# A change to a kernel

A Trainium2 kernel in raw Bass. Each change is traced through the code before it is run; then its result is given, and at the end why.

## The inputs

The reference program's inputs, by name, type and shape:

~~~text
L0_attn_x: float32 [16, 1024, 256]
L0_attn_log_A: float32 [256, 32]
L0_attn_B_w: float32 [32, 256]
L0_attn_B_b: float32 [32]
L0_attn_C_w: float32 [32, 256]
L0_attn_C_b: float32 [32]
L0_attn_D_skip: float32 [256]
L0_attn_dt_w: float32 [256, 256]
L0_attn_dt_b: float32 [256]
L0_ffn_wg: float32 [256, 8]
L0_ffn_w1: float32 [8, 256, 1024]
L0_ffn_b1: float32 [8, 1024]
L0_ffn_w2: float32 [8, 1024, 256]
L0_ffn_b2: float32 [8, 256]
~~~

## The kernel

This version passes the check below. Parts that the changes do not touch are left out, as marked.

~~~python
from contextlib import ExitStack
import concourse.bass as bass
from concourse import mybir
ALU = mybir.AluOpType
ACT = mybir.ActivationFunctionType
AX = mybir.AxisListType.X
F32 = mybir.dt.float32
BF16 = mybir.dt.bfloat16
I32 = mybir.dt.int32
P = 128
EPS = 1e-5
def ssm_moe(nc, x, log_a, bc_wt, bc_b, d_skip, dt_wt, dt_b, wg, w1, b1_t, w2, b2,
            ident_d, upper_d, emin_d, iota_d, tokval_d, rsum_d, out):
    B, S, D = x.shape
    T = B * S
    N = log_a.shape[1] // 2
    R = 4
    RD = P // R
    NJ = N // R
    NQ = D // RD
    E, _, H = w1.shape
    CAP = 2 * T // E
    NT = T // P
    KD = D // P
    HALF = S // 2
    TB = HALF // P
    NG = 8
    HPB = N // NG
    STEPS = B * 2 * HPB
    SPE = STEPS // E
    SPS = 2 * HPB
    JPS = 2
    GPP = NQ // 2
    G = 4
    U = 4
    NGRP = NT // G
    HC = H // P
    SL = 2 * T // STEPS
    SJ = SL // P
    Q = S // NG
    LPE = CAP // P
    BIG = float(1 << 20)
# ... lines 43 to 49 stand in the diff
    def groups(a):
        return a.rearrange("(i j p) d -> i p j d", p=P, j=G)
    with ExitStack() as ctx:
        def sb(name, shape, dt=F32):
            return ctx.enter_context(nc.sbuf_tensor(name, shape, dt))
        def sem(name):
            return ctx.enter_context(nc.semaphore(name))
        bank = ctx.enter_context(nc.psum_tensor("bank", [P, 8, 512], F32))
        ident = sb("ident", [P, P])
# ... lines 59 to 70 left out
        wg_sb = sb("wg_sb", [P, KD, E])
# ... lines 72 to 83 left out
        mv = sb("mv", [P, 2, G, 2])
        rstd = sb("rstd", [P, 2, G])
        eps_c = sb("eps_c", [P, 1])
        b_sb = sb("b_sb", [P, 2, S])
# ... lines 88 to 90 left out
        xt_in = dt[:].rearrange("p a t -> p (a t)").rearrange("p (a j d) -> p a j d", a=U, d=D)
        xn = h[:, 0:GPP].rearrange("p a t -> p (a t)").rearrange("p (a j d) -> p a j d", a=U, d=D)
        logit, pos, oh0, oh1 = (dtx[:, i, :].rearrange("p (i e) -> p i e", e=E) for i in range(4))
# ... lines 94 to 100 left out
        e2 = hc[:, 3, HALF - NT:]
        tmp_i, tmp_i2 = (hc[:, 3, n * NT:(n + 1) * NT].bitcast(I32) for n in range(2))
        OHB = 8
        oh_c = hc[:, 4:8].bitcast(BF16).rearrange("p a t -> p (a t)").rearrange("p (s i c r) -> p s i c r", s=2, c=E * LPE, r=2)
# ... lines 105 to 111 stand in the diff
        map_g = sb("map_g", [P, E * LPE])
        slot_dst = sb("slot_dst", [P, SJ + E * LPE + SJ], I32)
        slot_tok = sb("slot_tok", [P, SJ + E * LPE + 2 * SJ], I32)
        slot_k = sb("slot_k", [P, E * LPE, 2])
# ... lines 116 to 122 stand in the diff
        za = sb("za", [P, KD, Q])
        ze = sb("ze", [P, KD, Q])
        bcv = sb("bcv", [2 * N, Q])
        gidx = sb("gidx", [P, SJ], I32)
# ... lines 127 to 130 left out
        xgt = sb("xgt", [P, KD, SL])
        ht = sb("ht", [P, HC, SL])
        o_sb = sb("o_sb", [P, 2, SJ, D])
        y_ps = bank[:, 0:2, :]
# ... lines 135 to 140 stand in the diff
        bc_ps = bank[0:2 * N, 6, KD * Q:(KD + 1) * Q]
        zl_ps = bank[:, 6, KD * Q:2 * KD * Q].rearrange("p (k t) -> p k t", k=KD)
        turn_ps = bank[:, 6, :].rearrange("p (k s) -> p k s", s=SL)
        waits_passed = sem("waits_passed")
        consts_in = sem("consts_in")
        weights_in = sem("weights_in")
        x_in = [sem(f"x_in{i}") for i in range(U)]
        stats_done = sem("stats_done")
        aggr_done = sem("aggr_done")
        std_done = sem("std_done")
# ... lines 151 to 163 stand in the diff
        pe_route = sem("pe_route")
        gate_in = sem("gate_in")
        gate_out = sem("gate_out")
        oh_ready = sem("oh_ready")
        oh_used = sem("oh_used")
        ohp_done = sem("ohp_done")
        low_ready = sem("low_ready")
        map_cleared = sem("map_cleared")
        map_ready = sem("map_ready")
        gates_ready = sem("gates_ready")
# ... lines 174 to 180 stand in the diff
        dtx_in = [sem(f"dtx_in{i}") for i in range(4)]
        dt_st = sem("dt_st")
        dtx_st = sem("dtx_st")
        b_st = sem("b_st")
# ... lines 185 to 190 left out
        fill_done = sem("fill_done")
        evac_done = sem("evac_done")
        xgt_filled = sem("xgt_filled")
        xgt_done = sem("xgt_done")
        c_ready = sem("c_ready")
        a_ready = sem("a_ready")
        u_ready = sem("u_ready")
        scan_done = sem("scan_done")
        hc_done = sem("hc_done")
        nsum_done = sem("nsum_done")
        gate_mul = sem("gate_mul")
        gate_ready = sem("gate_ready")
        yt_ready = sem("yt_ready")
        yt_turned = sem("yt_turned")
        y_evac = sem("y_evac")
        y_out = sem("y_out")
        prep_filled = sem("prep_filled")
        bcv_done = sem("bcv_done")
        v_done = sem("v_done")
        za_done = sem("za_done")
        ze_done = sem("ze_done")
        l_done = sem("l_done")
# ... lines 213 to 220 stand in the diff
        def settle(eng):
            eng.sem_inc(waits_passed, 1)
        def start_at_one(eng, *sems):
            for s in sems:
                eng.sem_inc(s, 1)
        block = ctx.enter_context(nc.Block())
        @block.sync
        def _(sp):
            start_at_one(sp, *xn_out, b_st, dt_st, dtx_st)
            x_g, xn_g = groups(xf), groups(xn_d[:, 0:D])
# ... lines 231 to 237 stand in the diff
                sp.dma_start(dst[:], src).then_inc(consts_in, 16)
            for dst, src in ((a_neg, log_a), (dtw, dt_wt.rearrange("(k p) e -> p k e", p=P)), (dtb, dt_b),
# ... lines 240 to 265 stand in the diff
            def load_w2(e):
                src = w2[bass.ds(e, 1)].rearrange("a (c p) d -> p (a c) d", p=P)
                sp.dma_start(w2_sb[:], src).then_inc(w2_in, 16)
            def load_bc(dst, sem_in, row, jj):
                first = jj // (2 * NG) % 4 * 2 * N + row + jj % NG * R
                src = bc_d[bass.ds(first, R), :].unsqueeze(0).to_broadcast([RD, R, S])
# ... lines 272 to 283 left out
            def store_bc(p, slot, q):
                sp.dma_start(bc_d[bass.ds(slot * 2 * N, 2 * N), bass.ds(q * Q, Q)], bcv[:]).then_inc(b_st, 16)
            def rows_of(t, par, q):
                return t[bass.ds(par * D, D), bass.ds(q * Q, Q)].rearrange("(k p) t -> p k t", p=P)
            def store_dt(p, par, q):
                sp.wait_ge(dt_done, p + 2)
                settle(sp)
                sp.dma_start(rows_of(dt_d, par, q), dt_n[:]).then_inc(dt_st, 16)
            def store_dtx(p, par, q):
# ... lines 293 to 300 stand in the diff
                             xf[i * rows:(i + 1) * rows].rearrange("(p r) d -> p (r d)", p=P)).then_inc(base_out, 16)
            load_w1(0)
            load_w2(0)
            with sp.Fori(0, NG) as q:
                sp.wait_ge(bcv_done, q + 1)
                settle(sp)
# ... lines 307 to 324 stand in the diff
                if gp == 0:
                    load_b(0, 0)
# ... lines 327 to 332 stand in the diff
                    bo, gh, ng = s // SPS, s // HPB % 2, s % HPB
                    b = e * (SPE // SPS) + bo
                    st = e * SPE + s
                    hf = 2 * b + gh
# ... lines 337 to 351 left out
                    def next_b(j):
                        sp.wait_ge(u_ready, st * NG + 4 * j + 3 + 2)
                        settle(sp)
                        sp.wait_ge(b_st, 16 * NG * (b + (2 if s % SPS == SPS - 1 else 1)) + 1)
                        settle(sp)
                        load_b(j, 2 * st + 2 + j)
                    def next_c(j):
                        sp.wait_ge(c_ready, 4 * st + (1 if j == 1 else 3) + 2)
# ... lines 360 to 372 stand in the diff
                    store_dt(NG + 1 + st, seq1 % 2, q1)
# ... lines 374 to 379 stand in the diff
                        next_dt(0)
                        next_dtx(3)
                    next_b(1)
                    if s == SPE - 1:
                        sp.wait_ge(fill_done, st * FS + FD)
# ... lines 385 to 405 left out
            for i in range(2):
                sp.wait_ge(b_in[i], 16 * (STEPS + 1))
                sp.wait_ge(c_in[i], 16 * (STEPS + 1))
            for gp in range(GPP):
                sp.wait_ge(dt_in[gp], 16 * (2 * B + 1))
                sp.wait_ge(dtx_in[gp], 16 * (2 * B + 1))
# ... lines 412 to 457 stand in the diff
                        src = xnt[:, bass.ds(par, 1), k, bass.ds(q * Q, Q)].rearrange("p a t -> p (a t)")
                        mm = pe.matmul(z_ps[:, g * Q:(g + 1) * Q], dtw[:, k, g * P:(g + 1) * P], src,
                                       start=(k == 0), stop=(k == KD - 1))
                return mm
            def prep_bc(par, q):
                for k in range(KD):
                    src = xnt[:, bass.ds(par, 1), k, bass.ds(q * Q, Q)].rearrange("p a t -> p (a t)")
                    mm = pe.matmul(bc_ps, bcw[:, k, :], src, start=(k == 0), stop=(k == KD - 1))
                return mm
            def prep(p, par, q):
                pe.wait_ge(dt_done, p + 1)
                prep_z(par, q)
                prep_bc(par, q).then_inc(prep_filled, 1)
            def count(k):
                pe.wait_ge(gate_in, k + 1)
                ohf = oh[k].rearrange("p i e -> p (i e)")
                for c in range(2):
# ... lines 475 to 500 stand in the diff
                        mm = turn(turn_ps[:, kk, j * P:(j + 1) * P], xg[:, buf, j, kk * P:(kk + 1) * P], True)
                mm.then_inc(xgt_filled, 1)
            def sum_states(th):
                for c in range(GPP):
                    mm = pe.matmul(y_ps[c * RD:(c + 1) * RD, th, :], rsum[:], hc[:, GPP * th + c, :],
                                   start=False, stop=True, skip_group_check=True, tile_position=(0, c * RD))
                mm.then_inc(nsum_done, 1)
            def turn_y(th):
                for tb in range(TB):
                    mm = turn(y_ps[:, th, tb * P:(tb + 1) * P], y_t[:, th, tb * P:(tb + 1) * P], True)
                mm.then_inc(yt_turned, 1)
            def add_skip(par, gh, th):
# ... lines 513 to 520 stand in the diff
            turn_slots(0)
            with pe.Fori(0, E) as e:
                for st_e in range(SPE):
                    b, s = e * (SPE // SPS) + st_e // SPS, st_e % SPS
                    st = b * SPS + s
                    gh, ng = s // HPB, s % HPB
                    hf = 2 * b + gh
                    def free(f):
                        pe.wait_ge(evac_done, st * FS + f + 1)
                        settle(pe)
                    def moe_up(f):
# ... lines 532 to 535 left out
                        for c in range(2):
                            ch = 2 * f + c
                            for kk in range(KD):
                                mm = pe.matmul(m_ps[:, c, :], w1_sb[:, kk, ch * P:(ch + 1) * P], xgt[:, kk, :],
                                               start=(kk == 0), stop=(kk == KD - 1))
                        mm.then_inc(fill_done, 1)
# ... lines 542 to 548 stand in the diff
                        pe.matmul(m_ps[:, j, :], ones[0:1, :], b2_row[:, bass.ds(e * D, D)],
                                  start=False, stop=True).then_inc(fill_done, 1)
                    def quad(i):
                        pe.wait_ge(hc_done, st * 4 + i + 2)
# ... lines 553 to 563 stand in the diff
                    def skip(th):
                        pe.wait_ge(y_evac, 2 * hf + th + 2)
                        settle(pe)
# ... lines 567 to 572 left out
                        y_turned(0)
                    prepare()
                    moe_up(3)
# ... lines 576 to 581 stand in the diff
                    if ng == 0:
                        y_turned(1)
                    moe_down(0)
# ... lines 585 to 589 left out
            for th in range(2):
                pe.wait_ge(hc_done, STEPS * 4 + th + 2)
                sum_states(th)
                pe.wait_ge(yt_ready, 2 * 2 * B + th + 1)
# ... lines 594 to 636 stand in the diff
                    ins = act.activation(zv[:, g, :], z_ps[:, g * Q:(g + 1) * Q], ACT.Identity, bias=dtb[:, g:g + 1])
                return ins
            def evac_bc(p):
                act.wait_ge(b_st, 16 * p + 1)
                return act.activation(bcv[:], bc_ps, ACT.Identity, bias=bcb[:, 0:1])
            def evac_prep(p):
                act.wait_ge(prep_filled, p + 1)
                evac_z(p).then_inc(v_done, 1)
                evac_bc(p).then_inc(bcv_done, 1)
            def softplus(p):
                act.activation(za[:], zv[:], ACT.Abs).then_inc(za_done, 1)
                act.wait_ge(za_done, p + 1)
                act.activation(ze[:], za[:], ACT.Exp, scale=-1.0).then_inc(ze_done, 1)
            def log_part(p):
                act.wait_ge(ze_done, p + 1)
                act.activation(zl_ps, ze[:], ACT.Ln, bias=1.0).then_inc(l_done, 1)
            def low_part(n, buf):
                act.wait_ge(ohp_done, n + 1)
# ... lines 655 to 675 stand in the diff
                act.wait_ge(xgt_filled, turned)
                act.activation(xgt[:], turn_ps, ACT.Copy).then_inc(xgt_done, 1)
                act.wait_ge(xgt_done, turned)
# ... lines 679 to 681 left out
            def y_up(th, gh, turned):
                act.wait_ge(yt_turned, turned)
                act.activation(y_sb[:, th * TB:(th + 1) * TB, gh * P:(gh + 1) * P],
                               y_ps[:, th, :].rearrange("p (j d) -> p j d", d=P), ACT.Copy).then_inc(y_evac, 1)
            act.wait_ge(gate_out, 2)
            act.wait_ge(zeroed, 2)
            for k in range(2):
                act.wait_ge(dt_in[k], 16)
                decay(k, k)
            slots_in(1)
            act.wait_ge(c_in[1], 16)
            act.activation(c_ps, c_sb[:, 1, 0:HALF], ACT.Copy).then_inc(c_ready, 1)
            with act.Fori(0, E) as e:
                for st_e in range(SPE):
                    b, s = e * (SPE // SPS) + st_e // SPS, st_e % SPS
                    st = b * SPS + s
                    gh, ng = s // HPB, s % HPB
                    hf = 2 * b + gh
                    p = NG + 2 + st
                    def filled(f):
                        act.wait_ge(fill_done, st * FS + f + 1)
                        settle(act)
                    def up_out(f):
                        filled(f)
                        for c in range(2):
                            ch = 2 * f + c
                            ins = act.activation(ht[:, ch, :], m_ps[:, c, :], ACT.Relu,
                                                 bias=b1_sb[:, bass.ds(e * HC + ch, 1)])
                        ins.then_inc(evac_done, 1)
                    def prep_out():
                        act.wait_ge(prep_filled, p + 1)
# ... lines 713 to 723 stand in the diff
                        if i == 0:
                            act.wait_ge(c_in[1], 16 * (st + 2))
                            act.wait_ge(dt_done, p + 2)
# ... lines 727 to 753 left out
                    for k in range(NG):
# ... lines 755 to 771 left out
                        if k == 2:
                            up_out(2)
                            if ng == 0:
                                if gh == 1:
                                    act.wait_ge(y_out, 16 * 2 * (b + 1))
                                y_up(0, 1 - gh, 2 * hf + 1)
# ... lines 778 to 783 stand in the diff
                            act.wait_ge(v_done, p + 1)
                            softplus(p)
                            c_copy(3)
# ... lines 787 to 797 left out
            act.wait_ge(hc_done, 4 * STEPS + 2)
            act.activation(c_ps, c_sb[:, 1, HALF:S], ACT.Copy).then_inc(c_ready, 1)
            act.wait_ge(y_out, 16 * 2 * B)
            for th in range(2):
                y_down(th, 4 * STEPS + th + 1 + NSUM0)
# ... lines 803 to 811 stand in the diff
                settle(pool)
                pool.tensor_tensor(dtx_n[:], dt_n[:],
                                   xnt[:, bass.ds(par, 1), :, bass.ds(q * Q, Q)].rearrange("p a k t -> p (a k) t"),
                                   ALU.mult).then_inc(prep_done, 1)
# ... lines 816 to 886 left out
            pool.wait_ge(o_scattered, 16 * SJ * (STEPS + 2))
            for th in range(2):
                pool.wait_ge(y_evac, 2 * 2 * B + th + 2)
                add_y(2 * B - 2 + th, th)
            pool.wait_ge(y_out, 16 * (2 * B + 2))
# ... lines 892 to 898 stand in the diff
                ins.then_inc(dve_seq, 1)
                dve.wait_ge(dve_seq, seq[0])
            dve.memset(eps_c[:], EPS)
# ... lines 902 to 905 left out
            def stats(par):
                for j in range(G):
                    ins = dve.bn_stats(bstat[:, j, :], xt_in[:, par, j, :])
                return ins
            def aggr(par):
# ... lines 911 to 947 stand in the diff
            for k in range(2):
                link(dve.tensor_reduce(mx[k], logit, AX, ALU.max))
                link(dve.tensor_tensor(pos, logit, per_i(mx[k]), ALU.is_equal))
# ... lines 951 to 956 left out
                dve.sem_inc(gate_in, 1)
            dve.tensor_tensor(e2, mx[1], mx[0], ALU.subtract).then_inc(gate_in, 1)
            def prep_dt(p):
                dve.wait_ge(l_done, p + 1)
                dve.wait_ge(dt_st, 16 * p + 1)
# ... lines 962 to 967 stand in the diff
                dve.wait_ge(pe_route, k + 1)
                for ee in range(E):
                    init = 0.0 if k == 0 else map_g[:, ee:ee + 1]
                    ins = dve.tensor_tensor_scan(pos[:, :, ee], ones[:, 0:NT], tot[:, :, ee], init, ALU.mult, ALU.add)
# ... lines 972 to 983 left out
                link(dve.tensor_scalar(prt[:, k, :], prt[:, k, :], 1.0 / LPE, None, ALU.mult))
                link(dve.tensor_scalar(idx[k], idx[k], float(E), float(LPE), ALU.add, ALU.mult))
                link(dve.tensor_tensor(col[:, k, :], col[:, k, :], idx[k], ALU.add))
# ... lines 987 to 992 stand in the diff
            link(dve.tensor_tensor(gates[:, :, 0], mx[1], loc[0], ALU.mult))
            link(dve.tensor_tensor(mx[0], mx[1], e2, ALU.mult))
            dve.tensor_tensor(gates[:, :, 1], mx[0], loc[1], ALU.mult).then_inc(gates_ready, 1)
# ... lines 996 to 1004 left out
            with dve.Fori(0, NG) as q:
                for o in range(OHQ):
                    g, buf = q * OHQ + o, o % 2
                    dve.wait_ge(oh_used, g + 1)
                    settle(dve)
                    dve.tensor_tensor(oh_p[:, buf], wide(iota_pair, P), pairs(prt_h, g, P), ALU.is_equal).then_inc(ohp_done, 1)
# ... lines 1011 to 1019 stand in the diff
            link(dve.tensor_tensor(map_f[:], map_f[:], map_low, ALU.add))
            link(dve.tensor_copy(tok, map_f[:]))
            dve.tensor_scalar(tok, tok, T - 1, None, ALU.bitwise_and).then_inc(map_ready, 1)
            dve.wait_ge(map_ready, 1)
# ... lines 1024 to 1029 left out
            def weigh(st, i):
                j, th = (0 if i in (2, 3) else 1), i % 2
                dve.wait_ge(c_ready, 4 * st + i + 2)
                dve.wait_ge(nsum_done, 4 * st + i - 1 + NSUM0)
                dve.wait_ge(scan_done, st * NG + (4 if j == 0 else 0) + SCAN0)
# ... lines 1035 to 1041 stand in the diff
                    dve.wait_ge(a_ready, st * NG + k + 2)
                    if k % GPP == 0:
                        dve.wait_ge(hc_done, 4 * st + (1 if k == 0 else 3))
                    dve.tensor_tensor_scan(h[:, k, :], a_ps[k % 2], u[:, k % UB, :], 0.0,
                                           ALU.mult, ALU.add).then_inc(scan_done, 1)
# ... lines 1047 to 1051 left out
def kernel(**inputs):
# ... lines 1053 to 1057 left out
    D = x.shape[2]
    N = g["L0_attn_log_A"].shape[1]
    E, H = g["L0_ffn_b1"].shape
    T = x.shape[0] * x.shape[1]
# ... lines 1062 to 1092 left out
~~~

## The check

Each version is built for the chip and then run in the instruction-level simulator with its race detector on. The run must end, and the outputs must be finite and agree with the reference within bounds. A version can fail by a data race, a semaphore race, a deadlock, NaN or inf, wrong values, a read of memory that it has not written, or a refusal by the build. The simulator fills memory that was never written with NaN and refuses most reads of bytes that still belong to an earlier tile.

## Change 1, to the kernel above

~~~diff
--- before.py
+++ after.py
@@ -43,7 +43,6 @@
     xf = x.rearrange("b s d -> (b s) d")
     outf = out.rearrange("b s d -> (b s) d")
     xn_d = nc.dram_tensor("xn_rows", [T, D + 2], F32, kind="Internal").ap()
-    xnt_d = nc.dram_tensor("xn_transposed", [KD, P, T], F32, kind="Internal").ap()
     bc_d = nc.dram_tensor("bc_rows", [4 * 2 * N, S], F32, kind="Internal").ap()
     dt_d = nc.dram_tensor("dt_rows", [2 * D, S], F32, kind="Internal").ap()
     dtx_d = nc.dram_tensor("dtx_rows", [2 * D, S], F32, kind="Internal").ap()
@@ -105,7 +104,6 @@
         gates = sb("gates", [P, NT, 2])
         UB = 4
         u = sb("u", [P, UB, S])
-        lt_sb = u[0:E, 0, :].rearrange("p (a t) -> p a t", a=2)
         oh_p, oh_low, oh_high = (u[:, i, :].bitcast(BF16).rearrange("p (s i c r) -> p s i c r", s=2, c=P, r=2)
                                  for i in range(1, 4))
         map_f = sb("map_f", [P, E * LPE])
@@ -116,7 +114,8 @@
         xnt = sb("xnt", [P, 2, KD, S])
         dt_n = sb("dt_n", [P, KD, Q])
         dtx_n = sb("dtx_n", [P, KD, Q])
-        xnt_out = b_sb[:].rearrange("p a (k t) -> p a k t", k=KD)
+        xnt_part = [xnt[:, i // 2, :, i % 2 * G * P:(i % 2 + 1) * G * P] for i in range(U)]
+        xr = sb("xr", [P, 2, D])
         y_t = sb("y_t", [P, 2, HALF])
         y_sb = sb("y_sb", [P, 2 * TB, D])
         zv = sb("zv", [P, KD, Q])
@@ -135,6 +134,7 @@
         a_ps = [bank[:, 2 + 2 * i:4 + 2 * i, :].rearrange("p b c -> p (b c)") for i in range(2)]
         c_ps = bank[:, 6, :]
         m_ps = bank[:, 7, :].rearrange("p (c s) -> p c s", s=SL)
+        x_ps = bank[:, 7, 0:KD * P].rearrange("p (k t) -> p k t", k=KD)
         map_ps = bank[:, 4, :]
         map_low, map_high = map_ps[:, 0:E * LPE], map_ps[:, E * LPE:2 * E * LPE]
         z_ps = bank[:, 6, 0:KD * Q]
@@ -151,13 +151,11 @@
         rstd_done = sem("rstd_done")
         xn_done = sem("xn_done")
         xn_out = [sem(f"xn_out{i}") for i in range(U)]
-        xnt_st = [sem(f"xnt_st{i}") for i in range(2)]
+        xr_in = [sem(f"xr_in{i}") for i in range(2)]
         base_out = sem("base_out")
         sk_used = sem("sk_used")
         turned = sem("turned")
         xnt_done = sem("xnt_done")
-        lt_done = sem("lt_done")
-        lt_copied = sem("lt_copied")
         logits_done = sem("logits_done")
         dve_seq = sem("dve_seq")
         zeroed = sem("zeroed")
@@ -174,7 +172,7 @@
         gates_out = sem("gates_out")
         setup_act = sem("setup_act")
         setup_dve = sem("setup_dve")
-        xnt_in = sem("xnt_in")
+        dtx_free = sem("dtx_free")
         b_in = [sem(f"b_in{i}") for i in range(2)]
         c_in = [sem(f"c_in{i}") for i in range(2)]
         dt_in = [sem(f"dt_in{i}") for i in range(4)]
@@ -213,8 +211,9 @@
         dt_done = sem("dt_done")
         prep_done = sem("prep_done")
         FD = HC // 2
-        FS = FD + SJ
-        TURNED0, XNT0, LT0, LOGITS0, SCAN0, NSUM0 = U, 2, 2, 2, UB, 2
+        XF = FD
+        FS = FD + 1 + SJ
+        TURNED0, XNT0, LOGITS0, SCAN0, NSUM0 = U, 2, U, UB, 2
         NBASE = B
         OHQ = 2 * NT // OHB // NG
         OHP = OHB // 2
@@ -231,7 +230,7 @@
             def load_x(par, grp):
                 sp.dma_start(xt_in[:, par], x_g[bass.ds(grp, 1)].rearrange("a p j d -> (a p) j d")).then_inc(x_in[par], 16)
             for r in range(U):
-                load_x(r, r)
+                load_x(r, U + r)
             for dst, src in ((ident, ident_d), (upper, upper_d), (emin, emin_d), (iota, iota_d),
                              (tokval, tokval_d), (rsum, rsum_d), (dskip, d_skip),
                              (wg_sb, wg.rearrange("(k p) e -> p k e", p=P))):
@@ -240,26 +239,22 @@
                              (bcw, bc_wt.rearrange("(k p) e -> p k e", p=P)), (bcb, bc_b),
                              (b1_sb, b1_t), (b2_row, b2.partition_broadcast(1))):
                 sp.dma_start(dst[:], src).then_inc(weights_in, 16)
-            def rows_out(grp, r):
-                sp.wait_ge(xn_done, grp + 2)
+            def rows_out(pos, grp, r):
+                sp.wait_ge(xn_done, pos + 2)
                 sp.dma_start(xn_g[bass.ds(grp, 1)].rearrange("a p j d -> (a p) j d"),
                              xn[:, r]).then_inc(xn_out[r], 16)
-            with sp.Fori(0, NGRP // U - 1) as ii:
+            with sp.Fori(0, NGRP // U - 2) as ii:
                 for r in range(U):
-                    rows_out(ii * U + r, r)
-                    load_x(r, ii * U + r + U)
+                    rows_out(ii * U + r, ii * U + r + U, r)
+                    load_x(r, ii * U + r + 2 * U)
             for r in range(U):
-                rows_out(NGRP - U + r, r)
-                if r == 0:
-                    load_x(0, 0)
-            for r in range(2):
-                sp.wait_ge(xnt_st[r], 16 * (NGRP // 2) + 1)
+                rows_out(NGRP - 2 * U + r, NGRP - U + r, r)
+                load_x(r, r)
+            for r in range(U):
+                rows_out(NGRP - U + r, r, r)
             for r in range(U):
                 sp.wait_ge(xn_out[r], 16 * (NGRP // U) + 1)
-                sp.wait_ge(x_in[r], 16 * (NGRP // U + (r == 0)))
-            def load_xnt(par, b):
-                src = xnt_d.rearrange("k p t -> p k t")[:, :, bass.ds(b * S, S)]
-                sp.dma_start(xnt[:, par], src).then_inc(xnt_in, 16)
+                sp.wait_ge(x_in[r], 16 * (NGRP // U))
             def load_w1(e):
                 src = w1[bass.ds(e, 1)].rearrange("a (k p) h -> p (a k) h", p=P)
                 sp.dma_start(w1_sb[:], src).then_inc(w1_in, 16)
@@ -293,8 +288,9 @@
                 sp.wait_ge(prep_done, p + 2)
                 settle(sp)
                 sp.dma_start(rows_of(dtx_d, par, q), dtx_n[:]).then_inc(dtx_st, 16)
-            load_xnt(0, 0)
-            load_xnt(1, 1)
+            def load_rows(buf, seq, q):
+                sp.dma_start(xr[:, buf, :], xn_d[bass.ds(seq * S + q * Q, Q), 0:D]).then_inc(xr_in[buf], 16)
+            load_rows(0, 1, 3)
             rows = T // NBASE
             for i in range(NBASE):
                 sp.dma_start(outf[i * rows:(i + 1) * rows].rearrange("(p r) d -> p (r d)", p=P),
@@ -307,18 +303,10 @@
                 store_bc(q, 0, q)
                 store_dt(q, 0, q)
                 store_dtx(q, 0, q)
-            sp.wait_ge(bcv_done, NG + 1)
-            store_bc(NG, 1, 0)
-            store_dt(NG, 1, 0)
-            store_dtx(NG, 1, 0)
-            sp.wait_ge(bcv_done, NG + 2)
-            store_bc(NG + 1, 1, 1)
-            sp.wait_ge(base_out, 16 * NBASE)
-            sp.wait_ge(xnt_in, 32)
-            sp.wait_ge(b_st, 16 * (NG + 2) + 1)
-            sp.wait_ge(dt_st, 16 * (NG + 1) + 1)
-            sp.wait_ge(dtx_st, 16 * (NG + 1) + 1)
-            sp.wait_ge(map_ready, 1)
+            sp.wait_ge(b_st, 16 * NG + 1)
+            sp.wait_ge(dt_st, 16 * NG + 1)
+            sp.wait_ge(dtx_st, 16 * NG + 1)
+            sp.wait_ge(dtx_free, 1)
             for gp in range(GPP):
                 load_dt(0, 0, gp)
                 load_dtx(0, 0, gp)
@@ -327,6 +315,17 @@
                     load_c(1, 1)
             load_b(1, 1)
             load_c(0, 0)
+            sp.wait_ge(bcv_done, NG + 1)
+            store_bc(NG, 1, 0)
+            store_dt(NG, 1, 0)
+            store_dtx(NG, 1, 0)
+            sp.wait_ge(bcv_done, NG + 2)
+            store_bc(NG + 1, 1, 1)
+            sp.wait_ge(base_out, 16 * NBASE)
+            sp.wait_ge(b_st, 16 * (NG + 2) + 1)
+            sp.wait_ge(dt_st, 16 * (NG + 1) + 1)
+            sp.wait_ge(dtx_st, 16 * (NG + 1) + 1)
+            sp.wait_ge(map_ready, 1)
             sp.wait_ge(gates_out, 16)
             with sp.Fori(0, E) as e:
                 for s in range(SPE):
@@ -360,13 +359,6 @@
                         settle(sp)
                         load_c(j, 2 * st + 2 - j)
                     last = ng == HPB - 1
-                    if ng == 1:
-                        sp.wait_ge(sk_used, 2 * (hf + 1))
-                        settle(sp)
-                        sp.wait_ge(xnt_in, 16 * (hf + 2))
-                        settle(sp)
-                        src = xnt_d.rearrange("k p t -> p k t")[:, gh, bass.ds((b + 2) % B * S, S)]
-                        sp.dma_start(xnt[:, bo, gh, :], src).then_inc(xnt_in, 16)
                     next_b(0)
                     if last:
                         next_dtx(0)
@@ -374,6 +366,9 @@
                     if last:
                         next_dtx(1)
                     store_dtx(NG + 1 + st, seq1 % 2, q1)
+                    sp.wait_ge(fill_done, st * FS + 1)
+                    settle(sp)
+                    load_rows((s + 1) % 2, (b + 1 + (s % SPS + 4) // NG) % B, (s % SPS + 4) % NG)
                     next_c(1)
                     if last:
                         next_dtx(2)
@@ -412,46 +407,39 @@
             sp.wait_ge(b_st, 16 * (NG + 2 + STEPS) + 1)
             sp.wait_ge(dt_st, 16 * (NG + 1 + STEPS) + 1)
             sp.wait_ge(dtx_st, 16 * (NG + 1 + STEPS) + 1)
-            sp.wait_ge(xnt_in, 16 * (2 * B + 2))
+            sp.wait_ge(xr_in[0], 16 * (STEPS // 2 + 1))
+            sp.wait_ge(xr_in[1], 16 * (STEPS // 2))
         @block.tensor
         def _(pe):
             def turn(dst, src, start):
                 return pe.matmul(dst, src, ident[:], start=start, stop=True, is_transpose=True, skip_group_check=True)
             pe.sem_inc(turned, TURNED0)
             pe.sem_inc(logits_done, LOGITS0)
-            pe.sem_inc(lt_done, LT0)
             pe.wait_ge(consts_in, 16 * 8)
             lg_ps = bank[:, 4:6, :].rearrange("p b c -> p (b c)")
-            def turn_group(grp, r):
-                pe.wait_ge(xn_done, grp + 2)
-                pe.wait_ge(xnt_done, grp - 1 + XNT0)
+            def turn_group(pos, r):
+                pe.wait_ge(xn_done, pos + 2)
+                pe.wait_ge(xnt_done, pos - 1 + XNT0)
                 for k in range(KD):
                     for j in range(G):
-                        mm = turn(bank[:, 2 * (r % 2) + k, j * P:(j + 1) * P], xn[:, r % U, j, k * P:(k + 1) * P], True)
+                        mm = turn(bank[:, 2 * (r % 2) + k, j * P:(j + 1) * P], xn[:, r, j, k * P:(k + 1) * P], True)
                 mm.then_inc(turned, 1)
-            def logits_group(grp, r):
-                pe.wait_ge(xnt_done, grp + 1 + XNT0)
-                for k in range(KD):
-                    mm = pe.matmul(bank[0:E, 6 + r % 2, :], wg_sb[:, k, :], xnt_out[:, r % 2, k, :],
-                                   start=(k == 0), stop=(k == KD - 1))
-                mm.then_inc(lt_done, 1)
-            def turn_logits(grp, r):
-                pe.wait_ge(lt_copied, grp + 1)
+            def logits_group(pos, r):
+                pe.wait_ge(xnt_done, pos + 1 + XNT0)
                 for j in range(G):
-                    mm = pe.matmul(lg_ps[:, bass.ds((grp * G + j) * E, E)], lt_sb[:, r % 2, j * P:(j + 1) * P],
-                                   ident[0:E, 0:E], start=True, stop=True)
+                    for k in range(KD):
+                        mm = pe.matmul(lg_ps[:, bass.ds((pos * G + j) * E, E)], xnt_part[r][:, k, j * P:(j + 1) * P],
+                                       wg_sb[:, k, :], start=(k == 0), stop=(k == KD - 1))
                 mm.then_inc(logits_done, 1)
             turn_group(0, 0)
             with pe.Fori(0, NGRP // U - 1) as ii:
                 for r in range(U):
+                    turn_group(ii * U + r + 1, (r + 1) % U)
                     logits_group(ii * U + r, r)
-                    turn_group(ii * U + r + 1, r + 1)
-                    turn_logits(ii * U + r, r)
             for r in range(U):
-                logits_group(NGRP - U + r, r)
                 if r < U - 1:
                     turn_group(NGRP - U + r + 1, r + 1)
-                turn_logits(NGRP - U + r, r)
+                logits_group(NGRP - U + r, r)
             def prep_z(par, q):
                 for g in range(KD):
                     for k in range(KD):
@@ -475,26 +463,32 @@
                     pe.matmul(bank[:, c, :], upper[:], ohf[:, c * 512:(c + 1) * 512], start=True, stop=True)
                     mm = pe.matmul(bank[:, 2 + c, :], ones[:], ohf[:, c * 512:(c + 1) * 512], start=True, stop=True)
                 mm.then_inc(pe_route, 1)
+            def map_batch(n, o):
+                pe.wait_ge(oh_ready, n + 1)
+                pe.wait_ge(low_ready, n + 1)
+                for r in range(OHB):
+                    i, k = r // 2, r % 2
+                    pe.matmul(map_low, oh_low[:, o % 2, i, :, k], oh_c[:, o % 2, i, :, k],
+                              start=False, stop=True, skip_group_check=True)
+                    mm = pe.matmul(map_high, oh_high[:, o % 2, i, :, k], oh_c[:, o % 2, i, :, k],
+                                   start=False, stop=True, skip_group_check=True)
+                mm.then_inc(oh_used, 1)
+            pe.wait_ge(weights_in, 16 * 7)
             for k in range(2):
+                prep(k, 0, k)
                 count(k)
                 if k == 0:
                     pe.wait_ge(gate_out, 1)
             pe.wait_ge(map_cleared, 1)
-            pe.wait_ge(weights_in, 16 * 7)
-            pe.wait_ge(xnt_in, 32)
-            with pe.Fori(0, NG) as q:
-                prep(q, 0, q)
+            with pe.Fori(0, NG - 2) as q:
+                prep(q + 2, 0, q + 2)
                 for o in range(OHQ):
                     n = q * OHQ + o
-                    pe.wait_ge(oh_ready, n + 1)
-                    pe.wait_ge(low_ready, n + 1)
-                    for r in range(OHB):
-                        i, k = r // 2, r % 2
-                        pe.matmul(map_low, oh_low[:, o % 2, i, :, k], oh_c[:, o % 2, i, :, k],
-                                  start=False, stop=True, skip_group_check=True)
-                        mm = pe.matmul(map_high, oh_high[:, o % 2, i, :, k], oh_c[:, o % 2, i, :, k],
-                                       start=False, stop=True, skip_group_check=True)
-                    mm.then_inc(oh_used, 1)
+                    map_batch(n, o)
+            for q in (NG - 2, NG - 1):
+                prep(q + 2, 1, q + 2 - NG)
+                for o in range(OHQ):
+                    map_batch(q * OHQ + o, o)
             def turn_slots(buf):
                 for kk in range(KD):
                     for j in range(SJ):
@@ -513,8 +507,6 @@
                 pe.matmul(y_ps[:, th, :], dskip_m[:, gh, :],
                           xnt[:, bass.ds(par, 1), gh, th * HALF:(th + 1) * HALF].rearrange("p a t -> p (a t)"),
                           start=True, stop=True, skip_group_check=True).then_inc(sk_used, 1)
-            for p in (NG, NG + 1):
-                prep(p, 1, p - NG)
             pe.wait_ge(map_ready, 1)
             pe.wait_ge(dt_done, NG + 3)
             pe.wait_ge(xg_in, 16 * SJ)
@@ -542,7 +534,7 @@
                     def moe_down(j):
                         if j == 0:
                             pe.wait_ge(w2_in, 16 * (e + 1))
-                        free(FD + j)
+                        free(FD + 1 + j)
                         for c in range(HC):
                             pe.matmul(m_ps[:, j, :], ht[:, c, j * P:(j + 1) * P], w2_sb[:, c, :],
                                       start=(c == 0), stop=False)
@@ -553,11 +545,16 @@
                         sum_states(i % 2)
                     def prepare():
                         par, q = (b + 1 + (s + 2) // NG) % 2, (s + 2) % NG
-                        pe.wait_ge(xnt_in, 16 * (hf + 2 + ng // 2))
                         pe.wait_ge(hc_done, st * 4 + 3)
                         settle(pe)
                         prep_z(par, q)
                         prep_bc(par, q).then_inc(prep_filled, 1)
+                    def turn_rows():
+                        pe.wait_ge(xr_in[s % 2], 16 * (e * (SPE // 2) + st_e // 2 + 1))
+                        free(XF)
+                        for kk in range(KD):
+                            mm = turn(x_ps[:, kk, :], xr[:, s % 2, kk * P:(kk + 1) * P], True)
+                        mm.then_inc(fill_done, 1)
                     def y_turned(th):
                         pe.wait_ge(yt_ready, 2 * hf + th + 1)
                         turn_y(th)
@@ -576,6 +573,7 @@
                     if ng == 0:
                         skip(0)
                     quad(1)
+                    turn_rows()
                     pe.wait_ge(xg_in, 16 * SJ * (st + 2))
                     pe.wait_ge(hc_done, st * 4 + 4)
                     turn_slots((s + 1) % 2)
@@ -594,43 +592,33 @@
                 turn_y(th)
         @block.scalar
         def _(act):
-            start_at_one(act, *xnt_st, evac_done, a_ready, c_ready, y_evac, gate_ready)
+            start_at_one(act, evac_done, a_ready, c_ready, y_evac, gate_ready)
             act.sem_inc(xnt_done, XNT0)
             act.wait_ge(setup_dve, 1)
             act.wait_ge(aggr_done, 1)
             def std(par):
                 return act.activation(rstd[:, par, :], mv[:, par, :, 1], ACT.Sqrt, bias=eps_c[:, 0:1])
-            xnt_g = xnt_d.rearrange("k p (i t) -> i p k t", t=G * P)
+            def turned_out(pos, r):
+                act.wait_ge(turned, pos + 1 + TURNED0)
+                act.wait_ge(logits_done, pos - U + 1 + LOGITS0)
+                act.activation(xnt_part[r], bank[:, 2 * (r % 2):2 * (r % 2) + 2, :], ACT.Copy).then_inc(xnt_done, 1)
             std(0).then_inc(std_done, 1)
-            with act.Fori(0, NGRP // U) as ii:
+            with act.Fori(0, NGRP // U - 1) as ii:
                 for r in range(U):
-                    grp = ii * U + r
-                    act.wait_ge(aggr_done, grp + 2)
-                    act.wait_ge(xn_done, grp + 1)
+                    act.wait_ge(aggr_done, ii * U + r + 2)
+                    settle(act)
                     std((r + 1) % 2).then_inc(std_done, 1)
-                    act.wait_ge(turned, grp + 1 + TURNED0)
-                    act.wait_ge(xnt_st[r % 2], 16 * (ii * (U // 2) + r // 2) + 1)
-                    act.wait_ge(lt_done, grp - 1 + LT0)
-                    act.activation(xnt_out[:, r % 2].rearrange("p k t -> p (k t)"),
-                                   bank[:, 2 * (r % 2):2 * (r % 2) + 2, :].rearrange("p b c -> p (b c)"),
-                                   ACT.Copy).then_inc(xnt_done, 1)
-                    act.wait_ge(xnt_done, grp + 1 + XNT0)
-                    act.dma_start(xnt_g[bass.ds(grp, 1)].rearrange("a p k t -> (a p) k t"),
-                                  xnt_out[:, r % 2]).then_inc(xnt_st[r % 2], 16)
-                    act.wait_ge(lt_done, grp + 1 + LT0)
-                    act.wait_ge(logits_done, grp - 1 + LOGITS0)
-                    settle(act)
-                    act.activation(lt_sb[:, r % 2, :], bank[0:E, 6 + r % 2, :], ACT.Copy).then_inc(lt_copied, 1)
+                    turned_out(ii * U + r, r)
+            for r in range(U):
+                if r < U - 1:
+                    act.wait_ge(aggr_done, NGRP - U + r + 2)
+                    std((r + 1) % 2).then_inc(std_done, 1)
+                turned_out(NGRP - U + r, r)
             act.preload_act_table_set("natural_log_exp_and_others")
             act.wait_ge(weights_in, 16 * 7)
             act.activation(a_neg[:], a_neg[:], ACT.Exp).then_inc(setup_act, 1)
             act.wait_ge(setup_act, 1)
             act.mul(a_neg[:], a_neg[:], -1.0).then_inc(setup_act, 1)
-            act.wait_ge(gate_in, 3)
-            act.activation(e2, e2, ACT.Exp).then_inc(setup_act, 1)
-            act.wait_ge(setup_act, 3)
-            act.wait_ge(gates_ready, 1)
-            act.dma_start(xn_d[:, D:D + 2].rearrange("(i p) d -> p i d", p=P), gates[:]).then_inc(gates_out, 16)
             def evac_z(p):
                 act.wait_ge(dt_done, p + 1)
                 for g in range(KD):
@@ -655,21 +643,28 @@
                 act.activation(oh_low[:, buf].rearrange("p i c r -> p (i c r)"),
                                oh_p[:, buf].rearrange("p i c r -> p (i c r)"), ACT.Copy,
                                scale=tokval[:, 0:1]).then_inc(low_ready, 1)
+            def first_prep(p):
+                evac_prep(p)
+                act.wait_ge(v_done, p + 1)
+                softplus(p)
+                log_part(p)
+            first_prep(0)
+            act.wait_ge(gate_in, 3)
+            act.activation(e2, e2, ACT.Exp).then_inc(setup_act, 1)
+            act.wait_ge(setup_act, 3)
+            first_prep(1)
+            act.wait_ge(gates_ready, 1)
+            act.dma_start(xn_d[:, D:D + 2].rearrange("(i p) d -> p i d", p=P), gates[:]).then_inc(gates_out, 16)
             with act.Fori(0, NG) as q:
                 for o in range(OHQ):
                     low_part(q * OHQ + o, o % 2)
                     if o == 0:
-                        evac_prep(q)
-                        act.wait_ge(v_done, q + 1)
+                        evac_prep(q + 2)
+                        act.wait_ge(v_done, q + 3)
                     if o == 1:
-                        softplus(q)
+                        softplus(q + 2)
                     if o == 2:
-                        log_part(q)
-            for p in (NG, NG + 1):
-                evac_prep(p)
-                act.wait_ge(v_done, p + 1)
-                softplus(p)
-                log_part(p)
+                        log_part(q + 2)
             def decay(k, col):
                 act.activation(a_ps[k % 2], dt[:, k % GPP, :], ACT.Exp, scale=a_neg[:, col:col + 1]).then_inc(a_ready, 1)
             def slots_in(turned):
@@ -713,11 +708,16 @@
                         evac_z(p).then_inc(v_done, 1)
                         evac_bc(p).then_inc(bcv_done, 1)
                         act.wait_ge(bcv_done, p + 1)
+                    def rows_turned():
+                        filled(XF)
+                        par, q = (b + 1 + (s + 3) // NG) % 2, (s + 3) % NG
+                        act.activation(xnt[:, bass.ds(par, 1), :, q * Q:(q + 1) * Q].rearrange("p a k t -> p (a k) t"),
+                                       x_ps, ACT.Copy).then_inc(evac_done, 1)
                     def down_out(j):
                         if j == 0:
                             act.wait_ge(o_scattered, 16 * SJ * (st + 1))
                             act.wait_ge(gate_ready, st + 2)
-                        filled(FD + j)
+                        filled(FD + 1 + j)
                         act.activation(o_sb[:, s % 2, j, :], m_ps[:, j, :], ACT.Copy,
                                        scale=gate[:, j:j + 1]).then_inc(evac_done, 1)
                     def c_copy(i):
@@ -778,6 +778,7 @@
                             lay_gather()
                         if k == 4:
                             up_out(3)
+                            rows_turned()
                             if ng == 0:
                                 y_down(1, 4 * st + 2 + NSUM0)
                             slots_in(st + 2)
@@ -803,9 +804,27 @@
                 y_up(th, 1, 2 * 2 * B + th + 1)
         @block.gpsimd
         def _(pool):
-            start_at_one(pool, u_ready, prep_done)
+            start_at_one(pool, u_ready, prep_done, xn_done)
             pool.memset(o_sb[:], 0.0).then_inc(zeroed, 1)
             pool.memset(y_sb[:], 0.0).then_inc(zeroed, 1)
+            def normalise(pos, ii, r):
+                pool.wait_ge(rstd_done, pos + 1)
+                settle(pool)
+                pool.wait_ge(xn_out[r], 16 * ii + 1)
+                settle(pool)
+                pool.wait_ge(turned, pos - U + 1 + TURNED0)
+                settle(pool)
+                for j in range(G):
+                    ins = pool.tensor_scalar(xn[:, r, j, :], xt_in[:, r, j, :], mv[:, r % 2, j, 0:1],
+                                             rstd[:, r % 2, j:j + 1], ALU.subtract, ALU.mult)
+                ins.then_inc(xn_done, 1)
+            with pool.Fori(0, NGRP // U) as ii:
+                for r in range(U):
+                    normalise(ii * U + r, ii, r)
+            pool.wait_ge(turned, NGRP + TURNED0)
+            for r in range(U):
+                pool.wait_ge(xn_out[r], 16 * (NGRP // U) + 1)
+            pool.memset(h[:, GPP:2 * GPP, :], 0.0).then_inc(zeroed, 1)
             def dtx_part(p, par, q):
                 pool.wait_ge(dt_done, p + 2)
                 pool.wait_ge(dtx_st, 16 * p + 1)
@@ -892,7 +911,7 @@
             pool.wait_ge(xg_in, 16 * SJ * (STEPS + 1))
         @block.vector
         def _(dve):
-            start_at_one(dve, xn_done, hc_done, dt_done)
+            start_at_one(dve, hc_done, dt_done)
             seq = [0]
             def link(ins):
                 seq[0] += 1
@@ -911,37 +930,32 @@
                 for j in range(G):
                     ins = dve.bn_aggr(mv[:, par, j, :], bstat[:, j, :])
                 return ins
-            dve.wait_ge(x_in[0], 16)
-            stats(0).then_inc(stats_done, 1)
-            dve.wait_ge(stats_done, 1)
-            aggr(0).then_inc(aggr_done, 1)
+            def group(pos, ii, r):
+                dve.wait_ge(x_in[r], 16 * (ii + 1))
+                dve.wait_ge(aggr_done, pos)
+                settle(dve)
+                stats(r).then_inc(stats_done, 1)
+                dve.wait_ge(stats_done, pos + 1)
+                settle(dve)
+                dve.wait_ge(xn_done, pos)
+                settle(dve)
+                aggr(r % 2).then_inc(aggr_done, 1)
+                dve.wait_ge(std_done, pos + 1)
+                settle(dve)
+                dve.reciprocal(rstd[:, r % 2, :], rstd[:, r % 2, :]).then_inc(rstd_done, 1)
             with dve.Fori(0, NGRP // U) as ii:
                 for r in range(U):
-                    grp, s2 = ii * U + r, r % 2
-                    dve.wait_ge(x_in[(r + 1) % U], 16 * (ii + 1 + (r + 1) // U))
-                    dve.wait_ge(aggr_done, grp + 1)
-                    stats((r + 1) % U).then_inc(stats_done, 1)
-                    dve.wait_ge(stats_done, grp + 2)
-                    settle(dve)
-                    dve.wait_ge(xn_done, grp + 1)
-                    settle(dve)
-                    aggr(1 - s2).then_inc(aggr_done, 1)
-                    dve.wait_ge(std_done, grp + 1)
-                    dve.reciprocal(rstd[:, s2, :], rstd[:, s2, :]).then_inc(rstd_done, 1)
-                    dve.wait_ge(rstd_done, grp + 1)
-                    dve.wait_ge(xn_out[r], 16 * ii + 1)
-                    dve.wait_ge(turned, grp - U + 1 + TURNED0)
-                    for j in range(G):
-                        ins = dve.tensor_scalar(xn[:, r, j, :], xt_in[:, r, j, :], mv[:, s2, j, 0:1],
-                                                rstd[:, s2, j:j + 1], ALU.subtract, ALU.mult)
-                    ins.then_inc(xn_done, 1)
+                    group(ii * U + r, ii, r)
             dve.wait_ge(logits_done, NGRP + LOGITS0)
             dve.wait_ge(consts_in, 16 * 8)
             for kk in range(KD):
                 dve.tensor_scalar(dskip_m[:, kk, :], ident[:], dskip[:, kk:kk + 1], None, ALU.mult)
             dve.tensor_copy(num_h[:], iota[:])
             dve.tensor_copy(iota_pair[:], iota[:].unsqueeze(2).to_broadcast([P, E * LPE, 2]))
-            link(dve.tensor_copy(logit.rearrange("p i e -> p (i e)"), bank[:, 4:6, :].rearrange("p b c -> p (b c)")))
+            first = U * G * E
+            logit_f, lg_f = logit.rearrange("p i e -> p (i e)"), bank[:, 4:6, :].rearrange("p b c -> p (b c)")
+            dve.tensor_copy(logit_f[:, first:NT * E], lg_f[:, 0:NT * E - first])
+            link(dve.tensor_copy(logit_f[:, 0:first], lg_f[:, NT * E - first:NT * E]))
             dve.memset(map_ps, 0.0).then_inc(map_cleared, 1)
             per_e = lambda t: t.unsqueeze(1).to_broadcast([P, NT, E])
             per_i = lambda t: t.unsqueeze(2).to_broadcast([P, NT, E])
@@ -962,6 +976,7 @@
                 dve.wait_ge(prep_done, p + 1)
                 dve.scalar_tensor_tensor(out=dt_n[:], in0=zv[:], scalar=0.0, in1=zl_ps,
                                          op0=ALU.max, op1=ALU.add).then_inc(dt_done, 1)
+            prep_dt(0)
             tot = bank[:, 2:4, :].rearrange("p b c -> p (b c)").rearrange("p (i e) -> p i e", e=E)
             before = bank[:, 0:2, :].rearrange("p b c -> p (b c)").rearrange("p (i e) -> p i e", e=E)
             for k in range(2):
@@ -987,6 +1002,8 @@
                 link(dve.tensor_scalar(loc[k], loc[k], float(CAP), None, ALU.is_lt))
                 link(dve.tensor_scalar(idx[k], loc[k], -BIG, BIG, ALU.mult, ALU.add))
                 link(dve.tensor_tensor(col[:, k, :], col[:, k, :], idx[k], ALU.add))
+            dve.sem_inc(dtx_free, 1)
+            prep_dt(1)
             dve.wait_ge(setup_act, 3)
             link(dve.tensor_scalar(mx[0], e2, 1.0, None, ALU.add))
             link(dve.reciprocal(mx[1], mx[0]))
@@ -1011,9 +1028,7 @@
                     dve.tensor_tensor(oh_c[:, buf], wide(iota_pair, E * LPE), pairs(col_h, g, E * LPE), ALU.is_equal)
                     dve.wait_ge(ohp_done, g + 1)
                     dve.tensor_tensor(oh_high[:, buf], oh_p[:, buf], pairs(num_h, g, P), ALU.mult).then_inc(oh_ready, 1)
-                prep_dt(q)
-            prep_dt(NG)
-            prep_dt(NG + 1)
+                prep_dt(q + 2)
             dve.wait_ge(oh_used, 2 * NT // OHB + 2)
             dst, tok = slot_dst[:, SJ:SJ + E * LPE], slot_tok[:, SJ:SJ + E * LPE]
             link(dve.tensor_scalar(map_f[:], map_high, float(P), -1.0, ALU.mult, ALU.add))
@@ -1035,7 +1050,8 @@
                 dve.tensor_tensor(hc[:, GPP * th:GPP * (th + 1), :], h[:, GPP * j:GPP * (j + 1), th * HALF:(th + 1) * HALF],
                                   c_ps.unsqueeze(1).to_broadcast([P, GPP, HALF]), ALU.mult).then_inc(hc_done, 1)
             dve.memset(y_ps.rearrange("p b c -> p (b c)"), 0.0).then_inc(nsum_done, NSUM0)
-            dve.memset(h[:, GPP:2 * GPP, :], 0.0).then_inc(scan_done, SCAN0)
+            dve.wait_ge(zeroed, 3)
+            dve.sem_inc(scan_done, SCAN0)
             with dve.Fori(0, STEPS) as st:
                 for k in range(NG):
                     dve.wait_ge(u_ready, st * NG + k + 2)
~~~

### Trace

1. Hunks in order.
- `xnt_d` and `lt_sb` go. `xnt_part` (views of `xnt`), `xr` and `x_ps` (bank 7) arrive.
- Semaphores: `xnt_st`, `lt_done`, `lt_copied`, `xnt_in` go; `xr_in`, `dtx_free` arrive.
- `FS` gains one fill, `XF = FD`. `LOGITS0` becomes `U`.
- SP: group order rotated by `U`. The first `load_dt`, `load_dtx`, `load_b`, `load_c` move ahead of `map_ready`. `load_rows` is added.
- PE: logits straight from `xnt_part`, preps two ahead, `turn_rows`.
- ACT: `turned_out`, `first_prep`, `rows_turned`.
- Pool: `normalise`, and the memset of `h[:, GPP:]`.
- DVE: `group`, rotated logit copy, `prep_dt` moved, `zeroed` wait.

2. Shapes. The two-bank count gives NT*E = 1024, and the sequence indexing `(s + 2) // NG` fits SPS = 8. With SPE = 16 this gives E = 8, B = 16, NT = 128, NGRP = 32, S = 1024, Q = 128, KD = 2, OHQ = 4, SJ = 2. The unrolled `moe_up(3)` and XF fit FD = 4, so FS = 7.

3. Does the rotation lose a group? The SP loop has six trips. Trip 0 stores pos 0..3 as groups 4..7 and loads 8..11. Trip 5 stores pos 20..23 and loads 28..31. The first tail stores groups 28..31 and loads 0..3; the last stores 0..3. Each `x_in` and each `xn_out` gets 8 increments of 16, matching `16 * (NGRP // U)`. Positions 28..31 leave sequences 0 and 1 in `xnt`: `xnt_part[0]` is sequence 0, tokens 0..511, and `xnt_part[3]` is sequence 1, tokens 512..1023.

4. Logits: `first` = 128, so `logit_f[128:1024]` takes `lg_f[0:896]` and `logit_f[0:128]` takes the last 128 columns. This is the inverse of the rotation. In `logits_group` each j writes 8 columns; k = 0 starts and k = 1 accumulates before another start in that bank. Clearing bits leaves the finished columns' data alone. The values hold.

5. Can the setup pipeline race or lock?
- `normalise(pos)` waits `turned` for pos+1. That counter starts at 4, so pos-4 has been turned before slot r is rewritten; `xn_out[r]` at 16*ii+1 covers the previous store.
- `turn_group(pos)` waits `xnt_done` for pos+1, which means pos-2 is evacuated, the same bank pair.
- `turned_out(pos)` waits `logits_done` for pos+1, so pos-4 has been read from `xnt_part[r]`.
- The removed ACT wait on `xn_done` is replaced by `aggr(pos)`, which comes after `dve.wait_ge(xn_done, pos)`; normalise pos-2 is complete, so neither `mv` nor `rstd` of that parity is still read.
- PE turns pos+1 before logits pos. That needs std(pos+1), which ACT issues before `turned_out(pos)`. No cycle at pos 0, 14 or 31.

6. Preps. PE does prep(0), count(0), prep(1), count(1). prep(1) needs `dt_done` 2, given by `prep_dt(0)`, which DVE runs before its route loop. `first_prep(0)` on ACT precedes the wait for `gate_in`. ACT's `first_prep(1)` waits `b_st` 17, from SP's store of prep 0. DVE `prep_dt(1)` needs Pool's dtx part 0, which needs only `dt_done` 2. The order progresses.

7. Steady rows. Step 0 turns xr[0], loaded as `(0, 1, 3)`, into sequence 1, q = 3. Step s = 5 loads (b+1+9//8, 1) = sequence b+2, q = 1, for step 6, whose target is `(s + 3) % NG` = 1. A buffer is refilled after `fill_done` at st*FS+1, past the previous step's fill XF that read it. `prepare` at s needs q = s+2, written by the previous step; `free(FD + 1)` of that step demanded `evac_done` past XF. The final `xr_in[0]` count is 16*65 and `xr_in[1]` 16*64, consistent with 128 loads plus one. At s = 127 the sequence wraps modulo B. `x_ps` occupies 256 of bank 7's 512 columns and is serialised by `free`.

8. The moved loads: which readers relied on `sp.wait_ge(map_ready, 1)` through the data they waited for? Before, `map_ready` preceded `load_dt`, hence preceded `dt_in[k]`. Now SP waits only
`b_st 16*NG+1`, `dt_st 16*NG+1`, `dtx_st 16*NG+1` and `dtx_free`.
Prep 7 is finished by DVE at `prep_dt(q + 2)` with q = 5, so the stores and then the loads can complete while q = 6 and 7 of the map batches (n = 24..31) remain.
For `dtx` itself, the `logit`, `pos`, `oh0`, `oh1` views: `dve.sem_inc(dtx_free, 1)` follows a linked instruction and both `pe_route` waits, so the destination is safe as far as printed lines show.

9. ACT is a consumer of `dt_in`. After its loop it runs
`act.wait_ge(gate_out, 2)`, `act.wait_ge(zeroed, 2)`, then `act.wait_ge(dt_in[k], 16)` and `decay(k, k)`.
`decay(0)` writes `a_ps[0]`, banks 2 and 3. `decay(1)` writes `a_ps[1]`, which is `bank[:, 4:6, :]`, banks 4 and 5. Yet `map_ps = bank[:, 4, :]` is where PE accumulates `map_low` and `map_high`, and where DVE reads them.

10. Does something else hold ACT back? Its last loop work is q = 7, o = 3: `low_part(31, 1)`. That ends with `low_ready` 32, which is itself what PE's batch 31 waits for; so PE's 16 matmuls into bank 4 come after low_part(31), concurrent with whatever ACT does next. `evac_prep(9)` and `log_part(9)` are at o = 0 and o = 2, earlier. `zeroed` 2 comes from Pool at the start. `gate_out` is raised in left-out lines; PE awaits 1 between the two counts, which fits one increment per count, freeing banks 0..3. `slots_in(1)`, which waits on a PE turn after `map_ready`, stands after both decays. Thus `c_ps` is protected, but `decay(1)` is not.

11. Follow it: `dt_in[1]` reaches 16 during batches 24..31. ACT finishes low_part(31), runs decay(0) (1024 columns), then decay(1) overwrites bank 4 with exponentials. PE batch 31 has no ordering against it. DVE's `tensor_scalar(map_f[:], map_high, ...)` after `oh_used`, and the following read of `map_low`, have none either. The PSUM page of the Trainium skill says two engines in one bank and quadrant at once raise a collision; here the same bytes are also written and read unordered.

12. Similar dependence for Pool: `u` shares bytes with `oh_p`, `oh_low`, `oh_high`, and `b_in`/`dtx_in` formerly implied `map_ready`. The first u products and their waits are left out, so this stays open. Likewise any hidden alias in `h[:, GPP:]` against Pool's early memset.

13. Weighing. Group rotation, logits, `xr` traffic and counters close. The missing order between `decay(1)` and the map bank is met on the printed lines, unless the left-out second `gate_out` comes after the map, which its place among the counts makes unlikely. The race detector should report it before values are compared. Forecast: a data race on PSUM bank 4 between ACT's `decay(1)` and PE/DVE map work.

Verdict before the run: it fails with a data race (chance of passing: 14 in 100).

### Result

The version failed with a data race.

~~~text
PsumBankConflict: PSUM bank conflict (core 0): Activation WRITE(bank) and the earlier PE WRITE(bank) both use PSUM bank 4, partitions 0-31, and nothing orders them: the earlier instruction is PE instruction #1076 and engine Activation is only synchronized with PE instructions through #1060.
Prior Instruction I-2956 :  PE Matmult out=[dt.float32@bank_set+2304:[[4096, 128], [1, 256]]] in=[dt.bfloat16@hc_set+5633:[[8192, 128], [2, 256]], dt.bfloat16@u_set+6913:[[8192, 128], [2, 128]]] start_tensor_calc=False stop_tensor_calc=True tile_size=(128, 128) tile_position=(0, 0)  update:S[oh_used]++1
Current Instruction I-5219 : ACT Activation wait:S[dt_in1]>=16 out=[dt.float32@bank_set+2048:[[4096, 128], [1, 1024]]] in=[dt.float32@dt_set+1024:[[4096, 128], [1, 1024]], 0, dt.float32@a_neg_set+1:[[64, 128], [1, 1]], 0] func=ActivationFunctionType.Exp  update:S[a_ready]++1
~~~

## Trying a fix

Steps 9 to 11 found this. I-5219, waiting only on `dt_in1`, is `decay(1)` writing from `bank` offset 2048, bank 4; I-2956, PE #1076, is a `map_high` matmul at offset 2304 raising `oh_used`. The repair must order `decay(1)` after the map's PE writes and DVE reads.

~~~diff
--- before.py
+++ after.py
@@ -683,4 +683,6 @@
             for k in range(2):
                 act.wait_ge(dt_in[k], 16)
+                if k == 1:
+                    act.wait_ge(map_ready, 1)
                 decay(k, k)
             slots_in(1)
~~~

DVE raises `map_ready` after its `oh_used` wait and linked bank 4 reads, so `decay(1)` follows both. ACT has already issued `low_part(31)` and `log_part(9)`, so no cycle appears. The early loads stay, and `decay(0)` touches only banks 2 and 3. The risk is Pool: `u` shares bytes with the one-hot tiles. Its gathers likely wait for the map before the products, but those lines are left out. A pass is more likely than not. Chance of passing: 70 in 100.

The patched version passed the check.

The run confirms that the wait before `decay(1)` removes the conflict with no deadlock or further race in the simulator; the patched version was not run on a chip. It cures the fault. It gives up only the overlap of `decay(1)` with the end of the map: `slots_in(1)`, next on ACT, already waited for a PE turn that follows `map_ready`. `decay(0)` and the early loads stay. That Pool's gathers hold back its `u` products was a guess at left-out lines.

## Why change 1 failed

The rule comes from the code and the message: the exponential of `decay(1)` may start only after the last map matmul and the DVE reads of the map.

In the passing kernel SP executed `sp.wait_ge(map_ready, 1)` before `load_dt`, so `act.wait_ge(dt_in[k], 16)` implied a finished map.

ACT's last `low_part(31, 1)` orders it only behind `oh_used` 32, two of which are initial by the final count `2 * NT // OHB + 2`. That covers batches 0 to 29 and leaves 30 and 31 open.

A chip is exposed too: the PSUM page says two engines in one bank and quadrant at once raise a collision, and the exponentials can overwrite the map bytes anyway. No chip run was made.

The trace in hindsight. Steps 8 to 11 decided it. The trace named batch 31; the message reports batch 30, which is equally unordered: PE #1076 is 16 matmuls, one batch, past #1060, the last of batch 29.

Step 10 rested on left-out lines for `gate_out`; the error confirms that it did not hold ACT back. Step 12's doubts, the `u` bytes shared with `oh_p`, `oh_low` and `oh_high` and the early memset of `h[:, GPP:]`, concern code that the patched version leaves unchanged. The simulator accepts it there; the lines that decide it are left out.

To carry over. When a DMA load moves ahead of a wait, list every consumer of its semaphore on every engine and check what each one writes, PSUM aliases included, because the load's completion may have carried that wait for them.
